# A change to a kernel

A Trainium2 kernel in Tile. Each change is traced through the code before it is run; then its result is given, and at the end why.

## The inputs

The reference program's inputs, by name, type and shape:

~~~text
x: float32 [16, 128, 32, 32]
L0_conv_gn_weight: float32 [128]
L0_conv_gn_bias: float32 [128]
L0_conv_w_qkv: float32 [384, 128]
L0_conv_w_out: float32 [128, 128]
L0_conv_b_out: float32 [128]
L0_ffn_sigma: float32 [16]
L0_ffn_phi: float32 [4096, 16]
L0_ffn_M_u: float32 [4, 3, 128, 128]
L0_ffn_M_phi_plus: float32 [4, 16, 128, 128]
L0_ffn_M_phi_minus: float32 [4, 16, 128, 128]
L0_ffn_log_weights: float32 [4]
L0_ffn_gumbel: float32 [4]
L1_conv_w1: float32 [128, 128, 3, 3]
L1_conv_w2: float32 [128, 128, 3, 3]
L1_conv_gamma1: float32 [128]
L1_conv_beta1: float32 [128]
L1_conv_mean1: float32 [128]
L1_conv_var1: float32 [128]
L1_conv_gamma2: float32 [128]
L1_conv_beta2: float32 [128]
L1_conv_mean2: float32 [128]
L1_conv_var2: float32 [128]
L1_ffn_gate_w: float32 [64, 128]
L1_ffn_gate_b: float32 [64]
L1_ffn_weight1: float32 [64, 129, 512]
L1_ffn_weight2: float32 [64, 513, 128]
~~~

## The kernel

This version passes the check below. Parts that the changes do not touch are left out, as marked.

~~~python
from contextlib import ExitStack
import concourse.bass as bass
import concourse.tile as tile
from concourse import mybir
from concourse.masks import make_identity
from concourse._compat import with_exitstack
F32 = mybir.dt.float32
AF = mybir.ActivationFunctionType
ALU = mybir.AluOpType
AX = mybir.AxisListType
PSUM = bass.MemoryType.PSUM
P = 128
B, C, H, W = 16, 128, 32, 32
N = H * W
NT = N // 128
HALF = 512
HEADS, DH = 4, 32
# ... lines 18 to 31 stand in the diff
MB = 8
E, HID = 64, 512
NHC = HID // P
TOPK = 8
NPAIR = B // 2
EG = 4
CG = 2 * B
HP = H + 2
(V_GNW, V_GNB, V_BOUT, V_G1, V_B1, V_M1, V_V1, V_G2, V_B2, V_M2, V_V2) = range(11)
@with_exitstack
def metaformer_kernel(ctx: ExitStack, tc: tile.TileContext, io: dict, out: bass.AP):
    nc = tc.nc
    xs = io["x"].rearrange("b c h w -> b c (h w)")
    outs = out.rearrange("b c h w -> b c (h w)")
    const = ctx.enter_context(tc.tile_pool(name="const", bufs=1))
    ident = const.tile([P, P], F32, name="ident")
# ... lines 48 to 58 left out
    xt = {}
# ... lines 60 to 82 left out
    def token_norm(dst, src, m, r):
        for j in range(NT):
            nc.vector.tensor_scalar(
                dst[:, j, :], src[:, j, :], m[:, j : j + 1], r[:, j : j + 1],
                ALU.subtract, ALU.mult,
            )
    def token_norm_act(work, dst, src, m, r):
        nm = work.tile([P, NT], F32, name="nm", tag="nm")
        nc.vector.scalar_tensor_tensor(nm, m, -1.0, r, ALU.mult, ALU.mult)
        for j in range(NT):
            nc.scalar.activation(
                dst[:, j, :], src[:, j, :], AF.Identity,
                bias=nm[:, j : j + 1], scale=r[:, j : j + 1],
            )
# ... lines 97 to 102 stand in the diff
    def interleave(sample, depth=2, every=5, beside=None):
        live, b, step = [], 0, 0
        while live or b < B:
            if b < B and len(live) < depth and step % every == 0:
                live.append(sample(b))
                b += 1
            step += 1
            for g in list(live):
                if next(g, live) is live:
                    live.remove(g)
            if beside is not None:
                next(beside, None)
# ... lines 115 to 128 stand in the diff
        soft = lconst.tile([P, NF], F32, name="soft")
        nc.vector.tensor_tensor(soft, lw[:, 0, :], lw[:, 1, :], ALU.add)
        st = lconst.tile([P, 8], F32, name="st")
        nc.vector.tensor_reduce(st[:, 0:1], soft, AX.X, ALU.max, negate=True)
        nc.scalar.activation(soft, soft, AF.Exp, bias=st[:, 0:1], accum_out=st[:, 1:2])
        nc.vector.reciprocal(st[:, 2:3], st[:, 1:2])
        nc.vector.tensor_scalar(soft, soft, st[:, 2:3], None, ALU.mult)
        nc.vector.tensor_reduce(st[:, 3:4], soft, AX.X, ALU.max)
        hard = lconst.tile([P, NF], F32, name="hard")
        nc.vector.tensor_scalar(hard, soft, st[:, 3:4], None, ALU.is_ge)
        nc.vector.memset(st[:, 4:5], 1.0)
        for i in range(NF):
            h = hard[:, i : i + 1]
            nc.vector.tensor_tensor(h, h, st[:, 4:5], ALU.mult)
            nc.vector.tensor_tensor(st[:, 4:5], st[:, 4:5], h, ALU.subtract)
# ... lines 144 to 150 stand in the diff
        sig = lconst.tile([P, 1], F32, name="sig")
        nc.sync.dma_start(sig, io["sigma"])
        nc.scalar.activation(sig, sig, AF.Sqrt)
        nc.scalar.activation(sig, sig, AF.Sqrt)
# ... lines 155 to 169 stand in the diff
            for b in range(2):
                load(b)
            wqk = aconst.tile([P, 2 * C], F32, name="wqk")
            nc.gpsimd.dma_start(wqk, io["w_qk"])
            wv = aconst.tile([P, C], F32, name="wv")
            nc.gpsimd.dma_start(wv, io["w_v"])
            wout = aconst.tile([P, C], F32, name="wout")
            nc.gpsimd.dma_start(wout, io["w_out"])
            mask = aconst.tile([P, P], F32, name="mask")
            nc.vector.memset(mask, 0.0)
            for h in range(HEADS):
                s = slice(h * DH, (h + 1) * DH)
                nc.vector.memset(mask[s, s], 1.0)
            mu = aconst.tile([P, NF, KU, C], F32, name="mu")
            nc.gpsimd.dma_start(mu, io["M_u"])
            nc.vector.tensor_scalar(mu[:, 0], mu[:, 0], wmix[:, 0:1], None, ALU.mult)
            for i in range(1, NF):
                nc.vector.scalar_tensor_tensor(
                    mu[:, i], mu[:, i], wmix[:, i : i + 1], mu[:, i - 1], ALU.mult, ALU.add
                )
            def big():
                return ps.tile([P, N], F32, name="big", tag="big", bufs=3)
            def attention(b):
                if b + 2 < B:
                    load(b + 2)
                xb = xt[b]
                pt = big().rearrange("p (j c) -> p j c", c=C)
                transpose_in(pt, xb)
                tok = work.tile([P, NT, C], F32, name="tok", tag="tok", bufs=3)
# ... lines 199 to 205 stand in the diff
                nc.vector.tensor_reduce(gt[:, NT:], gt[:, :NT], AX.X, ALU.add)
                yield
                pg = ps.tile([P, 1], F32, name="pg", tag="s")
                nc.tensor.matmul(pg, avg, gt[:, NT:], start=True, stop=True)
                ga = work.tile([P, 3], F32, name="ga", tag="ga")
# ... lines 211 to 216 stand in the diff
                nc.scalar.activation(xn, px, AF.Identity, bias=vec(V_GNB), scale=ga[:, 2:3])
                yield
                pk = big().rearrange("p (g d) -> p g d", d=DH)
                pkt = pk.rearrange("p (j h) d -> p j (h d)", h=HEADS)
                for j in range(NT):
# ... lines 222 to 225 left out
                ke = work.tile([P, NT * HEADS, DH], F32, name="ke", tag="ke")
                ket = ke.rearrange("p (j h) d -> p j (h d)", h=HEADS)
                ks = work.tile([P, 2, NT * HEADS], F32, name="ks", tag="ks")
                nc.vector.tensor_reduce(ks[:, 0, :], pk, AX.X, ALU.max)
                nc.vector.tensor_tensor(
                    ke, pk, ks[:, 0, :].unsqueeze(2).to_broadcast([P, NT * HEADS, DH]), ALU.subtract
# ... lines 232 to 248 left out
                pt = big().rearrange("p (j c) -> p j c", c=C)
# ... lines 250 to 262 left out
                yield
                pw = ps.tile([P, P], F32, name="pw", tag="s")
                nc.tensor.matmul(pw, cx, wout, start=True, stop=True)
                wy = work.tile([P, P], F32, name="wy", tag="wy")
                nc.vector.tensor_copy(wy, pw)
                yield
                pw = ps.tile([P, P], F32, name="pw", tag="s")
                nc.tensor.matmul(pw, wv, wy, start=True, stop=True)
                wt = work.tile([P, P], F32, name="wt", tag="wt")
                nc.vector.tensor_copy(wt, pw)
                yield
                py = big()
                for hf in range(2):
                    cs = slice(hf * HALF, (hf + 1) * HALF)
                    nc.tensor.matmul(py[:, cs], wt, xn[:, cs], start=True, stop=True)
# ... lines 278 to 286 stand in the diff
                token_norm_act(work, ub, ub, m, r)
                yield
# ... lines 289 to 295 stand in the diff
                    for tap in range(KU):
                        a = max(lo, tap)
                        nc.tensor.matmul(
                            pa[:, a:hi], mu[:, NF - 1 - si, tap, :], u[:, a - tap : hi - tap],
                            start=(tap == 0), stop=(tap == KU - 1),
                        )
                    if si == 2:
                        yield
                nc.vector.tensor_tensor(xb, pa, xb, ALU.add)
                nc.sync.dma_start(xd[b], xb)
            def filters():
                nc.sync.dma_start(wf, io["wf"])
                for m in range(EPR // MB):
                    es = slice(m * MB, (m + 1) * MB)
                    for i in range(NF):
                        mi = setup.tile([P, MB, C], F32, name="mi", tag="mi")
                        nc.sync.dma_start(mi, io["M_phi"][i, :, es, :])
                        yield
                        yield
                        if i == 0:
                            nc.vector.tensor_scalar(mst[:, es, :], mi, coef[:, 0:1], None, ALU.mult)
                        else:
# ... lines 318 to 489 stand in the diff
        es = slice(g * EG, (g + 1) * EG)
        w1t = pool.tile([P, EG, HID], F32, name="w1t", tag="w1t")
        nc.sync.dma_start(w1t, w1[es, 0:C, :].rearrange("e d h -> d e h"))
        w2t = pool.tile([P, EG, NHC, C], F32, name="w2t", tag="w2t")
        nc.sync.dma_start(
            w2t.rearrange("p e c o -> p e (c o)"),
            w2[es, 0:HID, :].rearrange("e (p c) o -> p e (c o)", c=NHC),
        )
        expert_weights[g] = w1t, w2t
    with ExitStack() as c1:
# ... lines 500 to 505 stand in the diff
            nc.sync.dma_start(cwn, io[f"w{n + 1}"])
            cw.append(cwn)
        gw = cconst.tile([P, E], F32, name="gw")
        nc.sync.dma_start(gw, io["gate_w"])
        gb = cconst.tile([P, 1], F32, name="gb")
        for j in range(2):
            nc.sync.dma_start(gb[j * E : (j + 1) * E, :], io["gate_b"])
            nc.sync.dma_start(b2[j * E : (j + 1) * E, :], w2[:, HID, :])
        nc.sync.dma_start(b1, w1[:, C, :])
        bn = cconst.tile([P, 2, 2], F32, name="bn")
        for n, (g_, b_, m_, v_) in enumerate(((V_G1, V_B1, V_M1, V_V1), (V_G2, V_B2, V_M2, V_V2))):
            sc, sh = bn[:, n, 0:1], bn[:, n, 1:2]
            nc.scalar.activation(sc, vec(v_), AF.Sqrt, bias=eps5)
            nc.vector.reciprocal(sc, sc)
            nc.vector.tensor_tensor(sc, sc, vec(g_), ALU.mult)
# ... lines 521 to 523 left out
        for n in range(2):
            for i in range(2):
                pt = cconst.tile([P, HP, HP], F32, name=f"pad{n}{i}", tag=f"pad{n}{i}")
                nc.gpsimd.memset(pt, 0.0)
                pad[n].append(pt)
        def rows(t, hf):
            return t[:, 1 + hf * 16 : 1 + hf * 16 + 16, 1 : 1 + W]
        def conv(src, wt, hf):
            pc = ps.tile([P, 16, W], F32, name="pcv", tag="cv", bufs=3)
            for tap in range(9):
                dy, dx = divmod(tap, 3)
                nc.tensor.matmul(
                    pc, wt[:, tap, :],
                    src[:, hf * 16 + dy : hf * 16 + dy + 16, dx : dx + W],
                    start=(tap == 0), stop=(tap == 8),
                )
            return pc
        def big():
# ... lines 542 to 553 stand in the diff
            nc.scalar.copy(tok, pt)
            m, q, r = token_stats(work, pt, 1e-6)
            yield
            token_norm(tok, tok, m, r)
            yield
            px = big()
            transpose_out(px, tok)
            nc.scalar.copy(p1[:, 1 : 1 + H, 1 : 1 + W], px.rearrange("p (h w) -> p h w", w=W))
            yield
            for hf in range(2):
                pc = conv(p1, cw[0], hf)
                nc.scalar.activation(
                    rows(p2, hf), pc, AF.Relu, bias=bn[:, 0, 1:2], scale=bn[:, 0, 0:1]
                )
                yield
# ... lines 569 to 578 left out
            pt = tokens(big())
# ... lines 580 to 587 left out
            pu = big()
# ... lines 589 to 592 left out
            if j == 0:
                lgs[pr] = work.tile([P, N], F32, name="lg", tag="lg")
            lg = lgs[pr]
            js = slice(j * E, (j + 1) * E)
            pl = big()
            for hf in range(2):
                cs = slice(hf * HALF, (hf + 1) * HALF)
# ... lines 600 to 603 left out
            yield
            top = work.tile([P, TOPK], F32, name="top", tag="top")
            nc.vector.max(top, lg)
            lr = work.tile([P, N], F32, name="lr", tag="lr", bufs=1)
            nc.vector.match_replace(lr, top, lg, -3.0e38)
            nc.vector.tensor_tensor(lr, lg, lr, ALU.not_equal)
            ss = work.tile([P, 3], F32, name="ss", tag="ss")
            nc.vector.tensor_scalar(ss[:, 0:1], top[:, 0:1], -1.0, None, ALU.mult)
# ... lines 612 to 620 stand in the diff
            gtt = work.tile([P, NT, P], F32, name="gtt", tag="lr", bufs=1)
            nc.scalar.copy(gtt, pg)
            yield
            pp = ps.tile([P, C], F32, name="pp", tag="s", bufs=1)
            for i in range(NT):
                for jj in range(2):
                    es = slice(jj * E, (jj + 1) * E)
                    nc.tensor.matmul(
                        pp[es, :], gtt[:, i, es], toks[b - 1 + jj][:, i, :],
                        start=(i == 0), stop=(i == NT - 1), skip_group_check=True,
                    )
            pl = work.tile([P, C], F32, name="pl", tag="pl")
            nc.vector.tensor_copy(pl, pp)
            yield
            pp = ps.tile([P, P], F32, name="ppt", tag="s", bufs=1)
            nc.tensor.transpose(pp, pl, ident)
# ... lines 637 to 643 stand in the diff
    ed = edram.tile([E, CG, C], F32, name="ed")
# ... lines 645 to 651 stand in the diff
            ph = ps.tile([P, HID], F32, name="ph", tag="ph")
            for i in range(EG):
                e = g * EG + i
                nc.tensor.matmul(
                    ph[i * CG : (i + 1) * CG, :],
                    pooled[:, e : e + 2, :].rearrange("p e b -> p (e b)"), w1t[:, i, :],
                    start=True, stop=False, skip_group_check=True,
                )
            for i in range(EG):
                e = g * EG + i
                nc.tensor.matmul(
                    ph[i * CG : (i + 1) * CG, :], ident[0:E, e : e + 1].to_broadcast([E, CG]), b1,
                    start=False, stop=True, skip_group_check=True,
                )
            hs = work.tile([P, HID], F32, name="hs", tag="hs")
            nc.scalar.activation(hs, ph, AF.Gelu)
            return hs
        def output(g, hs):
            w2t = expert_weights[g][1]
            hv = hs.rearrange("q (p c) -> q c p", c=NHC)
            pt = ps.tile([P, NHC, P], F32, name="pht", tag="pht")
            for c in range(NHC):
                nc.tensor.transpose(pt[:, c, :], hv[:, c, :], ident)
            ht = work.tile([P, NHC, P], F32, name="ht", tag="ht")
            nc.vector.tensor_copy(ht, pt)
            po = ps.tile([P, C], F32, name="peo", tag="peo")
            for c in range(NHC):
                for i in range(EG):
                    cg = slice(i * CG, (i + 1) * CG)
                    nc.tensor.matmul(
                        po[cg, :], ht[:, c, cg], w2t[:, i, c, :],
                        start=(c == 0), stop=(c == NHC - 1), skip_group_check=True,
                    )
            og = work.tile([P, C], F32, name="og", tag="og")
            nc.vector.tensor_copy(og, po)
# ... lines 687 to 701 stand in the diff
            nc.sync.dma_start(
                ob[j * E : (j + 1) * E],
                ed[:, :B, :].rearrange("e (q j) o -> j e q o", j=2)[j],
            )
        nc.vector.tensor_tensor(ob, ob, b2.unsqueeze(1).to_broadcast([P, NPAIR, C]), ALU.add)
    with ExitStack() as f1:
        ps = f1.enter_context(tc.tile_pool(name="fps", bufs=4, space=PSUM))
        for pr in range(NPAIR):
            py = [ps.tile([P, N], F32, name=f"pfy{j}", tag="pfy") for j in range(2)]
            for hf in range(2):
                cs = slice(hf * HALF, (hf + 1) * HALF)
                for j in range(2):
                    js = slice(j * E, (j + 1) * E)
                    nc.tensor.matmul(
                        py[j][:, cs], ob[js, pr, :], gates[pr][js, cs], start=True, stop=True
# ... lines 717 to 721 left out
def layout(inputs):
    import numpy as np
    f = {k: np.asarray(v) for k, v in inputs.items()}
    a = {
# ... lines 726 to 729 left out
        "sigma": np.tile(f["L0_ffn_sigma"], P // K).reshape(P, 1),
# ... lines 731 to 735 left out
        "w1": f["L1_conv_w1"].transpose(1, 2, 3, 0).reshape(C, 9, C),
        "w2": f["L1_conv_w2"].transpose(1, 2, 3, 0).reshape(C, 9, C),
        "gate_w": f["L1_ffn_gate_w"].T,
        "gate_b": f["L1_ffn_gate_b"].reshape(E, 1),
        "weight1": f["L1_ffn_weight1"],
        "weight2": f["L1_ffn_weight2"],
        "vecs": np.stack(
# ... lines 743 to 746 left out
                    "L1_conv_gamma1", "L1_conv_beta1", "L1_conv_mean1", "L1_conv_var1",
                    "L1_conv_gamma2", "L1_conv_beta2", "L1_conv_mean2", "L1_conv_var2",
                )
            ],
# ... lines 751 to 770 stand in the diff
    from concourse.bass_utils import run_bass_kernel_spmd as _run
    nc = _bacc.Bacc("TRN2", target_bir_lowering=False, num_devices=1)
    arrays, io = {}, {}
    for name, a in layout(inputs).items():
        arrays[f"in_{name}"] = a
        io[name] = nc.dram_tensor(
            f"in_{name}", a.shape, mybir.dt.from_np(a.dtype), kind="ExternalInput"
        ).ap()
    out = nc.dram_tensor("out_0", (B, C, H, W), F32, kind="ExternalOutput").ap()
    with tile.TileContext(nc) as tc:
        metaformer_kernel(tc, io, out)
    r = _run(nc, [arrays], core_ids=[0])
    return r.results[0]["out_0"]
~~~

## The check

Each version is built for the chip and then run in the instruction-level simulator with its race detector on. The run must end, and the outputs must be finite and agree with the reference within bounds. A version can fail by a data race, a semaphore race, a deadlock, NaN or inf, wrong values, a read of memory that it has not written, or a refusal by the build. The simulator fills memory that was never written with NaN and refuses most reads of bytes that still belong to an earlier tile. Tile gives a tile its slot at its first write; tiles of one tag take their slots in the order in which the code first writes them, while other ready work may be reordered; a deadlock over slots is found when the kernel is built.

## Change 1, to the kernel above

~~~diff
--- before.py
+++ after.py
@@ -18,14 +18,12 @@
 SCALE = DH ** -0.5
 K, KU, NF = 16, 3, 4
 SEGS = [(0, 128), (128, 256), (256, 512), (512, 1024)]
-L = 256
-NBLK = N // L
+NQ = 8
+NM = NQ // 2
 NCH = 16
 JL = 8
-CB = 2 * JL
-CW = 2 * CB
-NQ = 4
-QC = NCH // NQ
+CW = 2 * NM * 2 * JL
+ROT = 0.5 ** 0.5
 KR = 2 * K
 RG = P // KR
 EPR = P // RG
@@ -97,6 +95,9 @@
     def transpose_in(pt, src):
         for j in range(NT):
             nc.tensor.transpose(pt[:, j, :], src[:, j * P : (j + 1) * P], ident)
+    def transpose_in_classes(pt, src):
+        for q in range(NQ):
+            nc.tensor.transpose(pt[:, q, :], src.rearrange("c (s q) -> c q s", q=NQ)[:, q], ident)
     def transpose_out(pt, src):
         for j in range(NT):
             nc.tensor.transpose(pt[:, j * P : (j + 1) * P], src[:, j, :], ident)
@@ -115,14 +116,13 @@
         if beside is not None:
             for _ in beside:
                 pass
+    dram = ctx.enter_context(tc.tile_pool(name="dram", bufs=1, space=bass.MemoryType.DRAM))
+    seg = const.tile([P, NF], F32, name="seg")
     with ExitStack() as l0:
-        dram = l0.enter_context(tc.tile_pool(name="dram", bufs=1, space=bass.MemoryType.DRAM))
         lconst = l0.enter_context(tc.tile_pool(name="lconst", bufs=1))
-        u0 = l0.enter_context(ExitStack())
-        upool = u0.enter_context(tc.tile_pool(name="upool", bufs=1, side="right"))
         xd = [dram.tile([P, N], F32, name=f"xd{b}", tag=f"xd{b}") for b in range(B)]
-        vd = [dram.tile([P, CB, NBLK, 3, B], F32, name=f"vd{c}", tag=f"vd{c}") for c in range(NCH)]
-        yd = [dram.tile([P, P, C], F32, name=f"yd{jh}", tag=f"yd{jh}") for jh in range(2)]
+        vd = dram.tile([B, P, NCH, CW], F32, name="vd", tag="vd")
+        yd = dram.tile([2 * NM, P, 2, B, C], F32, name="yd", tag="yd")
         lw = lconst.tile([P, 2, NF], F32, name="lw")
         nc.sync.dma_start(lw[:, 0, :], bass.AP(io["log_weights"].tensor, 0, [[0, P], [1, NF]]))
         nc.sync.dma_start(lw[:, 1, :], bass.AP(io["gumbel"].tensor, 0, [[0, P], [1, NF]]))
@@ -144,7 +144,6 @@
         wmix = lconst.tile([P, NF], F32, name="wmix")
         nc.vector.tensor_tensor(wmix, hard, soft, ALU.subtract)
         nc.vector.tensor_tensor(wmix, wmix, soft, ALU.add)
-        seg = lconst.tile([P, NF], F32, name="seg")
         nc.vector.tensor_copy(seg[:, 0:1], hard[:, 0:1])
         for i in range(1, NF):
             nc.vector.tensor_tensor(seg[:, i : i + 1], seg[:, i - 1 : i], hard[:, i : i + 1], ALU.add)
@@ -155,15 +154,64 @@
         coef = lconst.tile([P, NF], F32, name="coef")
         nc.vector.tensor_scalar(coef, wmix, sig, None, ALU.mult)
         mst = lconst.tile([P, EPR, C], F32, name="mst")
-        ph = lconst.tile([P, NBLK, NCH, CW], F32, name="ph")
-        wf = upool.tile([P, 2, NCH, CW], F32, name="wf")
-        utok = {}
+        ph = lconst.tile([P, NCH, CW], F32, name="ph")
         with ExitStack() as a0:
             aconst = a0.enter_context(tc.tile_pool(name="aconst", bufs=1))
             xpool = a0.enter_context(tc.tile_pool(name="xpool", bufs=6))
             setup = a0.enter_context(tc.tile_pool(name="setup", bufs=2))
             work = a0.enter_context(tc.tile_pool(name="awork", bufs=2))
             ps = a0.enter_context(tc.tile_pool(name="aps", bufs=2, space=PSUM))
+            wf = aconst.tile([P, NQ, 2 * P], F32, name="wf")
+            wfm = aconst.tile([P, NQ // 2, 2 * P], F32, name="wfm")
+            def class_values(parity, values):
+                pe = big().rearrange("p (i w) -> p i w", i=NM)
+                for i, q in enumerate((0, 2, 4, 6)):
+                    values(q + parity, pe[:, i])
+                t = work.tile([P, 2, 2 * P], F32, name="et", tag="et")
+                nc.scalar.copy(t, pe[:, 2:])
+                ab = work.tile([P, 2, 2, 2, P], F32, name=f"ab{parity}", tag=f"ab{parity}")
+                a, b = (ab[:, i].rearrange("p q r j -> p q (r j)") for i in range(2))
+                nc.vector.tensor_tensor(a, pe[:, :2], t, ALU.add)
+                if parity:
+                    ts = work.tile([P, 2, 2 * P], F32, name="ets", tag="ets")
+                    nc.scalar.mul(ts, pe[:, 2:], ROT)
+                    nc.vector.scalar_tensor_tensor(
+                        b.rearrange("p q w -> p (q w)"),
+                        pe[:, :2].rearrange("p q w -> p (q w)"), ROT,
+                        ts.rearrange("p q w -> p (q w)"), ALU.mult, ALU.subtract,
+                    )
+                else:
+                    nc.vector.tensor_tensor(b, pe[:, :2], t, ALU.subtract)
+                return ab
+            def butterflies(eng, ab, out, parity):
+                def dst(m, r):
+                    return out[:, :, parity, m, r, :]
+                def pair(m):
+                    return out[:, :, parity, m].rearrange("p c r j -> p r c j")
+                def split(t):
+                    return t.rearrange("p (c j) -> p c j", j=JL)
+                def split2(t):
+                    return t.rearrange("p r (c j) -> p r c j", j=JL)
+                a0, a2, b0, b2 = ab[:, 0, 0], ab[:, 0, 1], ab[:, 1, 0], ab[:, 1, 1]
+                eng.tensor_tensor(pair(0), split2(a0), split2(a2), ALU.add)
+                if parity == 0:
+                    eng.tensor_tensor(pair(2), split2(a0), split2(a2), ALU.subtract)
+                    for m, r, op in ((1, 0, ALU.add), (1, 1, ALU.subtract),
+                                     (3, 0, ALU.subtract), (3, 1, ALU.add)):
+                        eng.tensor_tensor(dst(m, r), split(b0[:, r]), split(b2[:, 1 - r]), op)
+                    return
+                eng.tensor_tensor(dst(2, 0), split(a0[:, 1]), split(a2[:, 1]), ALU.subtract)
+                eng.tensor_tensor(dst(2, 1), split(a2[:, 0]), split(a0[:, 0]), ALU.subtract)
+                sd = work.tile([P, 2, 2, P], F32, name="sd", tag="sd")
+                eng.tensor_tensor(sd[:, 0], ab[:, 1, :, 0], ab[:, 1, :, 1], ALU.add)
+                eng.tensor_tensor(sd[:, 1], ab[:, 1, :, 1], ab[:, 1, :, 0], ALU.subtract)
+                s1, s3, d1, d3 = (split(sd[:, i, q]) for i in range(2) for q in range(2))
+                eng.tensor_tensor(dst(1, 0), s1, d3, ALU.add)
+                eng.tensor_tensor(dst(1, 1), d1, s3, ALU.subtract)
+                eng.tensor_tensor(dst(3, 0), d1, s3, ALU.add)
+                eng.tensor_tensor(dst(3, 1), d3, s1, ALU.subtract)
+            def spectrum_tile():
+                return work.tile([P, NCH, 2, NM, 2, JL], F32, name="xf", tag="xf")
             def load(b):
                 xt[b] = xpool.tile([P, N], F32, name=f"x{b}", tag="x")
                 nc.sync.dma_start(xt[b], xs[b])
@@ -199,7 +247,7 @@
                 nc.scalar.copy(tok, pt)
                 m, q, r = token_stats(work, pt, 1e-6)
                 yield
-                token_norm(tok, tok, m, r)
+                token_norm_act(work, tok, tok, m, r)
                 gt = work.tile([P, NT + 1], F32, name="gt", tag="gt")
                 nc.vector.scalar_tensor_tensor(gt[:, :NT], q, 1.0 / C, r, ALU.mult, ALU.mult)
                 nc.vector.tensor_tensor(gt[:, :NT], gt[:, :NT], r, ALU.mult)
@@ -211,6 +259,7 @@
                 nc.vector.tensor_scalar(ga[:, 0:1], pg, 1.0 / NT, 1e-5, ALU.mult, ALU.add)
                 rsqrt(ga[:, 1:2], ga[:, 0:1], ga[:, 2:3])
                 nc.gpsimd.tensor_tensor(ga[:, 2:3], ga[:, 1:2], vec(V_GNW), ALU.mult)
+                yield
                 px = big()
                 transpose_out(px, tok)
                 xn = work.tile([P, N], F32, name="xn", tag="xn", bufs=3)
@@ -278,9 +327,8 @@
                 nc.vector.scalar_tensor_tensor(xb, py, vec(V_BOUT), xb, ALU.add, ALU.add)
                 yield
                 pt = big().rearrange("p (j c) -> p j c", c=C)
-                transpose_in(pt, xb)
-                ub = upool.tile([P, NT, C], F32, name=f"ut{b}", tag=f"ut{b}")
-                utok[b] = ub
+                transpose_in_classes(pt, xb)
+                ub = work.tile([P, NT, C], F32, name="ub", tag="ub")
                 nc.scalar.copy(ub, pt)
                 m, q, r = token_stats(work, pt, 1e-5)
                 yield
@@ -289,7 +337,24 @@
                 pu = big()
                 transpose_out(pu, ub)
                 u = work.tile([P, N], F32, name="u", tag="u")
-                nc.scalar.copy(u, pu)
+                nc.scalar.copy(
+                    u.rearrange("p (s q) -> p q s", q=NQ), pu.rearrange("p (q s) -> p q s", q=NQ)
+                )
+                yield
+                xf = spectrum_tile()
+                for parity in range(2):
+                    ab = class_values(
+                        parity,
+                        lambda q, dst: nc.tensor.matmul(
+                            dst, ub[:, q, :], wf[:, q, :], start=True, stop=True
+                        ),
+                    )
+                    butterflies(nc.vector if parity else nc.gpsimd, ab, xf, parity)
+                    yield
+                nc.sync.dma_start(
+                    vd[b].rearrange("p c w -> p (c w)"),
+                    xf.rearrange("p c x m r j -> p (c x m r j)"),
+                )
                 yield
                 pa = big()
                 for si, (lo, hi) in enumerate(SEGS):
@@ -318,172 +383,112 @@
                             nc.vector.scalar_tensor_tensor(
                                 mst[:, es, :], mi, coef[:, i : i + 1], mst[:, es, :], ALU.mult, ALU.add
                             )
-                wfm = setup.tile([P, 2, NCH, CW], F32, name="wfm", tag="wfm", bufs=1)
-                nc.sync.dma_start(wfm, io["wfm"])
-                for p in range(NBLK):
-                    phi = setup.tile([P, 2, 2, P], F32, name="phi", tag="phi")
-                    nc.sync.dma_start(phi, io["phi"][:, p])
+                nc.vector.tensor_scalar(wfm, wf[:, 1::2, :], -1.0, None, ALU.mult)
+                phi = setup.tile([P, NQ, 2, P], F32, name="phi", tag="phi", bufs=1)
+                nc.sync.dma_start(phi, io["phi"])
+                yield
+                def values(q, dst):
+                    for sgn in range(2):
+                        w = wfm[:, q // 2, :] if sgn and q % 2 else wf[:, q, :]
+                        nc.tensor.matmul(
+                            dst, phi[:, q, sgn, :], w, start=(sgn == 0), stop=(sgn == 1)
+                        )
+                xf = spectrum_tile()
+                for parity in range(2):
+                    butterflies(nc.vector, class_values(parity, values), xf, parity)
                     yield
-                    yield
-                    pp = ps.tile([P, NCH, CW], F32, name="pph", tag="s")
-                    for h in range(2):
-                        for sgn, w in enumerate((wf, wfm)):
-                            nc.tensor.matmul(
-                                pp, phi[:, h, sgn, :], w[:, h], start=(h == 0 and sgn == 0),
-                                stop=(h == 1 and sgn == 1),
-                            )
-                    nc.scalar.copy(ph[:, p], pp)
-            interleave(attention, 4, 4, filters())
-        wi = l0.enter_context(tc.tile_pool(name="wipool", bufs=1)).tile(
-            [P, 3, 2, 2, L], F32, name="wi"
-        )
-        nc.sync.dma_start(wi[:, 0], io["wi"])
-        for v, s in ((2, 3), (1, 2)):
-            nc.vector.tensor_scalar(wi[:, v], wi[:, 0], seg[:, NF - 1 - s : NF - s], None, ALU.mult)
-        nc.vector.tensor_scalar(
-            wi[:, 0, :, :, P:], wi[:, 0, :, :, P:], seg[:, NF - 2 : NF - 1], None, ALU.mult
-        )
-        with ExitStack() as f0:
-            vpool = f0.enter_context(tc.tile_pool(name="vpool", bufs=2))
-            psu = f0.enter_context(tc.tile_pool(name="psu", bufs=3, space=PSUM))
-            raw = []
-            for i in range(2):
-                r = vpool.tile([P, NBLK, QC, 2, CB], F32, name=f"raw{i}", tag=f"raw{i}", bufs=1)
-                nc.gpsimd.memset(r, 0.0)
-                raw.append(r)
-            for q in range(NQ):
-                v = vpool.tile([P, QC, CB, NBLK, 3, B], F32, name="v", tag="v")
-                for b in range(B):
-                    pu = psu.tile([P, NBLK, QC, 2, CB], F32, name="pu", tag="pu")
-                    for n in range(NBLK):
-                        for h in range(2):
-                            nc.tensor.matmul(
-                                pu[:, n].rearrange("p c r j -> p (c r j)"),
-                                utok[b][:, 2 * n + h, :],
-                                wf[:, h, q * QC : (q + 1) * QC, :].rearrange("p c w -> p (c w)"),
-                                start=(h == 0), stop=(h == 1),
-                            )
-                    r = raw[b % 2]
-                    nc.scalar.copy(r[:, 1:], pu[:, : NBLK - 1])
-                    vb = v.rearrange("p c j n k b -> p n c j k b")[:, :, :, :, :, b]
-                    nc.vector.tensor_tensor(
-                        vb[:, :, :, :, 1], pu[:, :, :, 0, :], r[:, :, :, 1, :], ALU.subtract
-                    )
-                    nc.vector.tensor_tensor(
-                        vb[:, :, :, :, 2], pu[:, :, :, 1, :], r[:, :, :, 0, :], ALU.add
-                    )
-                    nc.scalar.mul(vb[:, :, :, :, 0], vb[:, :, :, :, 2], -1.0)
-                for cl in range(QC):
-                    nc.sync.dma_start(vd[q * QC + cl], v[:, cl])
-        u0.close()
+                half = CW // 2
+                e, o = (xf[:, :, i].rearrange("p c m r j -> p c (m r j)") for i in range(2))
+                nc.vector.tensor_tensor(ph[:, :, :half], e, o, ALU.add)
+                nc.vector.tensor_tensor(ph[:, :, half:], e, o, ALU.subtract)
+            interleave(attention, 5, 4, filters())
         with ExitStack() as g0:
             gpl = g0.enter_context(tc.tile_pool(name="gpl", bufs=2))
             cpl = g0.enter_context(tc.tile_pool(name="cpl", bufs=2))
-            psg = g0.enter_context(tc.tile_pool(name="psg", bufs=1, space=PSUM))
-            psy = g0.enter_context(tc.tile_pool(name="psy", bufs=4, space=PSUM))
+            psg = g0.enter_context(tc.tile_pool(name="psg", bufs=6, space=PSUM))
+            psy = g0.enter_context(tc.tile_pool(name="psy", bufs=2, space=PSUM))
             gs, vs = {}, {}
             NB = EPR // 4
             def begin(c):
-                gs[c] = gpl.tile([P, NBLK, 2, CB, C], F32, name="g", tag="g")
-                vs[c] = cpl.tile([P, CB, NBLK, 3, B], F32, name="vc", tag="vc")
-                nc.sync.dma_start(vs[c], vd[c])
+                gs[c] = gpl.tile([P, CW, C], F32, name="g", tag="g")
+                xc = cpl.tile([P, B, 2, NM, 2, JL], F32, name="xc", tag="xc", bufs=1)
+                nc.sync.dma_start(
+                    xc.rearrange("p b x m r j -> p b (x m r j)"),
+                    vd.rearrange("b p c w -> p b c w")[:, :, c, :],
+                )
+                v = cpl.tile([P, 2 * NM * JL, 3, B], F32, name="v", tag="v")
+                vs[c] = v
+                vv = v.rearrange("p (x m j) k b -> p x k b m j", x=2, m=NM)
+                for r in range(2):
+                    for x, op in enumerate((ALU.add, ALU.subtract)):
+                        nc.gpsimd.tensor_tensor(
+                            vv[:, x, 1 + r], xc[:, :, 0, :, r, :], xc[:, :, 1, :, r, :], op
+                        )
+                nc.gpsimd.tensor_scalar(v[:, :, 0, :], v[:, :, 2, :], -1.0, None, ALU.mult)
             def generate(c, q):
-                pg = [psg.tile([P, 2, 4, NBLK, CW], F32, name=f"pg{i}", tag=f"pg{i}") for i in range(2)]
+                pg = [psg.tile([P, 4, CW], F32, name="pg", tag="pg") for r in range(RG)]
                 for i in range(4):
                     for r in range(RG):
                         rs = slice(r * KR, (r + 1) * KR)
                         nc.tensor.matmul(
-                            pg[r // 2][:, r % 2, i], mst[rs, 4 * q + i, :], ph[rs, :, c, :],
-                            start=True, stop=True,
+                            pg[r][:, i], mst[rs, 4 * q + i, :], ph[rs, c, :], start=True, stop=True,
                         )
-                gv = gs[c].rearrange("p n r j (g q i) -> p q (n r j) g i", g=RG, q=NB)[:, q]
-                for i in range(2):
-                    src = pg[i].rearrange("p g i n w -> p (n w) g i")
-                    dst = gv[:, :, 2 * i : 2 * i + 2, :]
-                    if i == 0:
+                for r in range(RG):
+                    dst = gs[c].rearrange("p w (g q i) -> p g q w i", g=RG, q=NB)[:, r, q]
+                    src = pg[r].rearrange("p i w -> p w i")
+                    if r % 2:
+                        nc.vector.tensor_copy(dst, src)
+                    else:
                         nc.scalar.copy(dst, src)
-                    else:
-                        nc.vector.tensor_copy(dst, src)
-            def multiply(c, k, py, fresh):
+            def multiply(c, m, x, py, fresh):
                 g, v = gs[c], vs[c]
-                queues = [[] for _ in range(NBLK)]
-                for jh in range(2):
-                    for n in range(NBLK):
-                        grp = NBLK - 1 - n if jh else n
-                        jj = jh * JL + k
-                        out = py[grp * 2 * B : (grp + 1) * 2 * B, k % 2, jh, :]
-                        for p in range(n + 1):
-                            for ri in range(2):
-                                queues[grp].append((
-                                    out,
-                                    v[:, jj, n - p, 1 - ri : 3 - ri, :].rearrange("p k b -> p (k b)"),
-                                    g[:, p, ri, jj, :],
-                                    p == 0 and ri == 0, p == n and ri == 1,
-                                ))
-                for step in range(len(queues[0])):
-                    for grp in range(NBLK):
-                        out, lhs, rhs, first, last = queues[grp][step]
-                        st = grp not in fresh
-                        fresh.add(grp)
-                        nc.tensor.matmul(
-                            out, lhs, rhs, start=st, stop=last, skip_group_check=True,
-                        )
+                for kl in range(JL // RG):
+                    for ri in range(2):
+                        for grp in range(RG):
+                            jl = RG * kl + grp
+                            rows = slice(grp * 2 * B, (grp + 1) * 2 * B)
+                            nc.tensor.matmul(
+                                py[rows, x, kl, :],
+                                v[:, (x * NM + m) * JL + jl, 1 - ri : 3 - ri, :]
+                                .rearrange("p k b -> p (k b)"),
+                                g[:, ((x * NM + m) * 2 + ri) * JL + jl, :],
+                                start=(grp not in fresh), stop=(ri == 1), skip_group_check=True,
+                            )
+                            fresh.add(grp)
             begin(0)
             for q in range(NB):
                 generate(0, q)
             for c in range(NCH):
                 if c + 1 < NCH:
                     begin(c + 1)
-                ys = cpl.tile([P, 2, JL, C], F32, name="ys", tag="ys")
-                for k in range(JL):
-                    if c + 1 < NCH:
-                        generate(c + 1, k)
-                    if k % 2 == 0:
-                        py = psy.tile([P, 2, 2, C], F32, name="py", tag="py")
-                        fresh = set()
-                    multiply(c, k, py, fresh)
-                    if k % 2 == 1:
-                        dst = ys[:, :, k - 1 : k + 1, :].rearrange("p h k e -> p k h e")
-                        if k % 4 == 1:
-                            nc.scalar.copy(dst, py)
-                        else:
-                            nc.vector.tensor_copy(dst, py)
-                for jh in range(2):
+                ys = cpl.tile([P, 2, NM, JL // RG, C], F32, name="ys", tag="ys")
+                for m in range(NM):
+                    py = psy.tile([P, 2, JL // RG, C], F32, name="py", tag="py")
+                    fresh = set()
+                    for x in range(2):
+                        if c + 1 < NCH:
+                            generate(c + 1, 2 * m + x)
+                        multiply(c, m, x, py, fresh)
+                    t = cpl.tile([P, 2, JL // RG, C], F32, name="yt", tag="yt")
+                    if m % 2:
+                        nc.vector.tensor_copy(t, py)
+                    else:
+                        nc.scalar.copy(t, py)
+                    nc.gpsimd.tensor_tensor(ys[:, 0, m], t[:, 0], t[:, 1], ALU.add)
+                    nc.gpsimd.tensor_tensor(ys[:, 1, m], t[:, 0], t[:, 1], ALU.subtract)
+                for kl in range(JL // RG):
+                    j0 = c * JL + kl * RG
                     nc.sync.dma_start(
-                        yd[jh][c * JL : (c + 1) * JL].rearrange("j p e -> p j e"), ys[:, jh]
+                        yd[:, j0 : j0 + RG].rearrange("x g r b e -> (g r b) x e"),
+                        ys.rearrange("p x m k e -> p k (x m) e")[:, kl],
                     )
-        xpool = ctx.enter_context(tc.tile_pool(name="xpool2", bufs=1, side="right"))
-        with ExitStack() as i0:
-            ypl = i0.enter_context(tc.tile_pool(name="ypl", bufs=3))
-            psi = i0.enter_context(tc.tile_pool(name="psi", bufs=3, space=PSUM))
-            for b in range(B):
-                xt[b] = xpool.tile([P, N], F32, name=f"x{b}", tag=f"x{b}")
-                nc.sync.dma_start(xt[b], xd[b])
-            for b in range(B):
-                yt = ypl.tile([P, 2, NBLK, 2, C], F32, name="yt", tag="yt")
-                for jh in range(2):
-                    nc.sync.dma_start(
-                        yt[:, jh],
-                        yd[jh].rearrange("j (n r b) e -> j b n r e", n=NBLK, r=2)[:, b],
-                    )
-                px = psi.tile([P, N], F32, name="px", tag="px")
-                for n in range(NBLK):
-                    for jh in range(2):
-                        for ri in range(2):
-                            nc.tensor.matmul(
-                                px[:, n * L : (n + 1) * L],
-                                yt[:, jh, NBLK - 1 - n if jh else n, ri, :],
-                                wi[:, min(n, 2), jh, ri, :],
-                                start=(jh == 0 and ri == 0), stop=(jh == 1 and ri == 1),
-                            )
-                nc.vector.tensor_tensor(xt[b], px, xt[b], ALU.add)
+    xpool = ctx.enter_context(tc.tile_pool(name="xpool2", bufs=1, side="right"))
     gpool = ctx.enter_context(tc.tile_pool(name="gpool", bufs=1))
-    gates = []
+    gd = [dram.tile([P, N], F32, name=f"gd{pr}", tag=f"gd{pr}") for pr in range(NPAIR)]
     pooled = gpool.tile([P, E + 1, B], F32, name="pooled")
     nc.vector.memset(pooled[:, E, :], 0.0)
     b1 = gpool.tile([E, HID], F32, name="b1")
     b2 = gpool.tile([P, C], F32, name="b2")
-    wexp = ctx.enter_context(tc.tile_pool(name="wexp", bufs=1))
     w1, w2 = io["weight1"], io["weight2"]
     expert_weights = {}
     def load_experts(pool, g):
@@ -500,6 +505,11 @@
         cconst = c1.enter_context(tc.tile_pool(name="cconst", bufs=1))
         work = c1.enter_context(tc.tile_pool(name="cwork", bufs=2))
         ps = c1.enter_context(tc.tile_pool(name="cps", bufs=2, space=PSUM))
+        wi = cconst.tile([P, NQ, 2, P], F32, name="wi")
+        nc.sync.dma_start(wi, io["wi"])
+        for si, (lo, hi) in enumerate(SEGS[1:], 1):
+            w = wi[:, :, :, lo // NQ : hi // NQ]
+            nc.vector.tensor_scalar(w, w, seg[:, NF - 1 - si : NF - si], None, ALU.mult)
         cw = []
         for n in range(2):
             cwn = cconst.tile([P, 9, C], F32, name=f"cw{n}", tag=f"cw{n}")
@@ -542,12 +552,73 @@
             return ps.tile([P, N], F32, name="big", tag="big", bufs=2)
         def tokens(t):
             return t.rearrange("p (j c) -> p j c", c=C)
+        yts = {}
+        def load(b):
+            xt[b] = xpool.tile([P, N], F32, name=f"x{b}", tag=f"x{b}")
+            nc.sync.dma_start(xt[b], xd[b])
+            yts[b] = work.tile([P, 2, NM, 2, C], F32, name="y", tag="y")
+            for r in range(2):
+                nc.sync.dma_start(
+                    yts[b].rearrange("p x m r e -> p r (x m) e")[:, r],
+                    yd.rearrange("x j r b e -> b r j x e")[b, r],
+                )
+        def classes(z, y):
+            def flat(t):
+                return t.rearrange("p r e -> p (r e)")
+            g = nc.gpsimd
+            a = y[:, 0].rearrange("p m r e -> p m (r e)")
+            zf = z.rearrange("p q r e -> p q (r e)")
+            g.tensor_tensor(zf[:, 1:4:2], a[:, :2], a[:, 2:], ALU.add)
+            g.tensor_tensor(zf[:, 5:8:2], a[:, :2], a[:, 2:], ALU.subtract)
+            g.tensor_tensor(zf[:, 0], zf[:, 1], zf[:, 3], ALU.add)
+            g.tensor_tensor(zf[:, 4], zf[:, 1], zf[:, 3], ALU.subtract)
+            for q, r, op in ((2, 0, ALU.subtract), (2, 1, ALU.add),
+                             (6, 0, ALU.add), (6, 1, ALU.subtract)):
+                g.tensor_tensor(z[:, q, r], z[:, 5, r], z[:, 7, 1 - r], op)
+            v = nc.vector
+            b = y[:, 1]
+            t = work.tile([P, 2, 2, C], F32, name="zc", tag="zc", bufs=1)
+            for i, r, op in ((0, 0, ALU.subtract), (0, 1, ALU.add),
+                             (1, 0, ALU.add), (1, 1, ALU.subtract)):
+                v.tensor_tensor(t[:, i, r], b[:, 0, r], b[:, 2, 1 - r], op)
+            sd = work.tile([P, 2, 2, C], F32, name="zs", tag="zs", bufs=1)
+            v.tensor_tensor(sd[:, 0], b[:, 1::2, 0], b[:, 1::2, 1], ALU.add)
+            v.tensor_tensor(sd[:, 1], b[:, 1::2, 0], b[:, 1::2, 1], ALU.subtract)
+            d = work.tile([P, 2, 2, C], F32, name="zd", tag="zd", bufs=1)
+            v.tensor_tensor(d[:, 0, 0], sd[:, 1, 0], sd[:, 0, 1], ALU.subtract)
+            v.tensor_tensor(d[:, 0, 1], sd[:, 0, 0], sd[:, 1, 1], ALU.add)
+            v.tensor_tensor(d[:, 1, 0], sd[:, 1, 0], sd[:, 0, 1], ALU.add)
+            v.tensor_tensor(d[:, 1, 1], sd[:, 0, 0], sd[:, 1, 1], ALU.subtract)
+            for q, sc in ((1, ROT), (5, -ROT)):
+                v.scalar_tensor_tensor(
+                    zf[:, q], flat(d[:, 0]), sc, flat(t[:, 0]), ALU.mult, ALU.add
+                )
+            for q, r, sc in ((3, 0, -ROT), (3, 1, ROT), (7, 0, ROT), (7, 1, -ROT)):
+                v.scalar_tensor_tensor(
+                    z[:, q, r], d[:, 1, 1 - r], sc, t[:, 1, r], ALU.mult, ALU.add
+                )
+        load(0)
         toks = {}
         lgs = {}
         def convolve_and_route(b):
-            xb = xt[b]
             pr, j = divmod(b, 2)
             p1, p2 = pad[0][b % 2], pad[1][b % 2]
+            if b + 1 < B:
+                load(b + 1)
+            xb = xt[b]
+            z = work.tile([P, NQ, 2, C], F32, name="z", tag="z", bufs=1)
+            classes(z, yts.pop(b))
+            yield
+            px = big()
+            for q in range(NQ):
+                for r in range(2):
+                    nc.tensor.matmul(
+                        px[:, q * P : (q + 1) * P], z[:, q, r, :], wi[:, q, r, :],
+                        start=(r == 0), stop=(r == 1),
+                    )
+            xv = xb.rearrange("p (s q) -> p q s", q=NQ)
+            nc.vector.tensor_tensor(xv, px.rearrange("p (q s) -> p q s", q=NQ), xv, ALU.add)
+            yield
             pt = tokens(big())
             transpose_in(pt, xb)
             tok = work.tile([P, NT, C], F32, name="tok", tag="tok")
@@ -612,9 +683,9 @@
             nc.scalar.activation(lg, lg, AF.Exp, bias=ss[:, 0:1], accum_out=ss[:, 1:2])
             yield
             nc.vector.reciprocal(ss[:, 2:3], ss[:, 1:2])
-            gt = gpool.tile([P, N], F32, name=f"gt{pr}", tag=f"gt{pr}")
-            gates.append(gt)
+            gt = work.tile([P, N], F32, name="gt", tag="gt")
             nc.vector.scalar_tensor_tensor(gt, lg, ss[:, 2:3], lr, ALU.mult, ALU.mult)
+            nc.sync.dma_start(gd[pr], gt)
             yield
             pg = tokens(big())
             transpose_in(pg, gt)
@@ -637,7 +708,6 @@
             nc.vector.tensor_copy(
                 pooled[:, :E, 2 * pr : 2 * pr + 2], pp.rearrange("p (j e) -> p e j", j=2)
             )
-        load_experts(wexp, 0)
         interleave(convolve_and_route, 4, 4)
     epool = ctx.enter_context(tc.tile_pool(name="epool", bufs=1))
     edram = ctx.enter_context(tc.tile_pool(name="edram", bufs=1, space=bass.MemoryType.DRAM))
@@ -645,7 +715,7 @@
     ob = epool.tile([P, NPAIR, C], F32, name="ob")
     with ExitStack() as e1:
         work = e1.enter_context(tc.tile_pool(name="ework", bufs=2))
-        wexp2 = e1.enter_context(tc.tile_pool(name="wexp2", bufs=4))
+        wexp2 = e1.enter_context(tc.tile_pool(name="wexp2", bufs=5))
         ps = e1.enter_context(tc.tile_pool(name="eps", bufs=2, space=PSUM))
         def hidden(g):
             w1t = expert_weights[g][0]
@@ -687,15 +757,20 @@
             nc.gpsimd.dma_start(
                 ed[g * EG : (g + 1) * EG].rearrange("e b o -> (e b) o"), og
             )
-        for g in range(1, 5):
+        for g in range(5):
             load_experts(wexp2, g)
+        gates = []
+        for pr in range(NPAIR):
+            gt = epool.tile([P, N], F32, name=f"gt{pr}", tag=f"gt{pr}")
+            nc.sync.dma_start(gt, gd[pr])
+            gates.append(gt)
         last = None
         for g in range(E // EG):
             hs = hidden(g)
             if last is not None:
                 output(g - 1, last)
                 if g + 4 < E // EG:
-                    load_experts(wexp if (g + 4) % 5 == 0 else wexp2, g + 4)
+                    load_experts(wexp2, g + 4)
             last = hs
         output(E // EG - 1, last)
         for j in range(2):
@@ -751,20 +826,16 @@
             axis=1,
         ),
     }
-    taps = f["L0_ffn_phi"][:N].reshape(NBLK, 2, P, K).transpose(2, 0, 1, 3)
-    phi = np.zeros((P, NBLK, 2, 2, RG, 2, K), np.float32)
-    for s in range(2):
-        phi[:, :, :, s, :, s, :] = taps[:, :, :, None, :]
-    a["phi"] = phi.reshape(P, NBLK, 2, 2, P)
-    j = np.arange(L).reshape(2, NCH, JL).transpose(1, 0, 2).reshape(NCH, CB)
-    t = np.arange(L).reshape(2, P).T
-    ang = 2 * np.pi * ((t[:, :, None, None] * (4 * j + 1)) % (4 * L)) / (4 * L)
-    wf = np.stack([np.cos(ang), -np.sin(ang)], 3).reshape(P, 2, NCH, CW)
-    a["wf"] = wf.astype(np.float32)
-    a["wfm"] = (wf * np.where(np.arange(P) % 2, -1, 1)[:, None, None, None]).astype(np.float32)
-    j, t = np.arange(L).reshape(2, P).T, np.arange(L)
-    ang = 2 * np.pi * (((4 * j[:, :, None] + 1) * t) % (4 * L)) / (4 * L)
-    a["wi"] = (np.stack([np.cos(ang), -np.sin(ang)], 2) / L).astype(np.float32)
+    taps = f["L0_ffn_phi"][:N].reshape(P, NQ, K)
+    phi = np.zeros((P, NQ, 2, RG, 2, K), np.float32)
+    for i in range(2):
+        phi[:, :, i, :, i, :] = taps[:, :, None, :]
+    a["phi"] = phi.reshape(P, NQ, 2, P)
+    j, t = np.arange(P), np.arange(N).reshape(P, NQ)
+    ang = 2 * np.pi * ((t[:, :, None] * (4 * j + 1)) % (4 * N)) / (4 * N)
+    a["wf"] = np.concatenate([np.cos(ang), -np.sin(ang)], 2).astype(np.float32)
+    ang = ang.transpose(2, 1, 0)
+    a["wi"] = (np.stack([np.cos(ang), -np.sin(ang)], 2) / N).astype(np.float32)
     return {k: np.ascontiguousarray(v) for k, v in a.items()}
 def kernel(**inputs):
     import concourse.bacc as _bacc
~~~

### Trace

**Step 1. Hunks in order.**
- Constants: L, NBLK, CB, QC go; NQ=8, NM=4, CW=2·4·2·8=128, ROT.
- `transpose_in_classes`: strided transposes into a two-bank tile.
- `dram` moves to ctx, `seg` to const; `vd` and `yd` become single DRAM tiles; `upool` goes.
- a0: `wf`, `wfm`, tags et, ets, ab0, ab1, sd, xf; butterflies on Vector and GpSimd.
- attention: a yield, tag ub, `vd[b]` stores; depth 5.
- filters: `phi`, `values`, `ph` in the new layout.
- g0: psg 6 banks, psy 2; new begin, generate, multiply.
- Inverse moves into c1: `wi`, `load`, `classes`, tags y, z, zc, zs, zd.
- Gates go through `gd`; wexp merges into wexp2 (bufs=5); layout is rewritten.

**Step 2. Forward math.** With t=8s+q and frequency j+128m, the extra phase is e^{-iπqm/4}. Even classes: `a`=(F0+F4, F2+F6), `b`=(F0−F4, F2−F6). For m=1, b0−i·b2 gives real b0r+b2i and imaginary b0i−b2r, the (1,0,ADD) and (1,1,SUB) entries. m=3 flips both. Odd m=2 is −i(a0−a2): real a0i−a2i, imaginary a2r−a0r, as written. Odd m=1, with s=r+i and d=i−r: real s1+d3, imaginary d1−s3. Odd m=3: d1+s3 and d3−s1. All agree. m+4 negates the odd part, which `begin` does with add and subtract for x=0, 1.

**Step 3. Forward shapes and banks.** `pe[:, i]` is 256 fp32, two per bank, so each matmul stays in one bank. In `values` each start/stop pair closes before its bank neighbour starts. PSUM is read by Scalar and Vector only; GpSimd gets `ab` and `xf`, both SBUF. Each Vector operation takes one PSUM tensor, since `t` and `ts` are SBUF. `split2(a0)` and `pair(0)` are both [P,2,16,8]. For filters, sign 1 needs (−1)^t = (−1)^q, supplied by `w = wfm[:, q // 2, :] if sgn and q % 2`, and wfm row q//2 is class q. Layout's `phi[:, :, i, :, i, :]` matches.

**Step 4. Is `wf` written before use?** `filters()` issues `nc.sync.dma_start(wf, io["wf"])` on its first `next`, in interleave step 0. attention(0) reaches its `wf` matmul many yields later. The write is traced first.

**Step 5. Slots in a0.** Attentions start at least 4 steps apart. ub is written at relative step 0 and last read at 4; u spans 2 to 7; xf spans 3 to 5. Two buffers hold each. The filters' xf spans about three steps, so two are open at most. et, ab and sd close inside one step. For x: attention b+4 issues `load(b + 2)` for x(b+6) while x(b) may be alive, seven names on six slots. Is that a cycle? The blocked DMA feeds only attention b+6, not started until b ends, and the remainder of b needs only tiles of b to b+4. Other ready work proceeds, so it closes. PSUM: big 3×2 plus s 2 is 8 banks.

**Step 6. a0 space.** Removed: upool 64+4 KiB, old wfm 4, phi 4. Added: wf 8, wfm 4, phi 8, ub 8, et 4, ets 4, ab 16, sd 4, xf 16: 72 against 76. ph stays 8 KiB. Smaller than before.

**Step 7. g0 space in bytes.** g 2·65536=131072; xc 8192; v 2·12288=24576; ys 2·8192=16384; yt 2·2048=4096: 184320. mst 16384 and ph 8192 bring 208896. Small lconst tiles add about 200. The const pool (ident 512, vectors, seg; some lines left out) is likely near 1.3 KB, giving about 210400 against about 212800. It fits unless the const tiles exceed about 3.7 KB.

**Step 8. generate and multiply.** `pg` [P,4,128] is one bank; four row groups write four different banks, as the row-tile rule in the Trainium skill's PSUM page requires. Six plus two banks is 8. q=2m+x runs 0 to 7=NB−1. For py, the first matmul of each grp (x=0, kl=0, ri=0) has start=True and clears its quadrant's bits. At kl=1 or x=1, ri=0 finds clear bits and overwrites; ri=1 accumulates. `fresh` is renewed for each py tile. The zero region is bank × quadrant, so the four groups do not disturb each other. Slices `1 - ri : 3 - ri` give (Re,Im)·gr, then (−Im,Re)·gi: a complex product. The g index ((x·4+m)·2+ri)·8+jl matches ph's order x m r j.

**Step 9. DRAM indexing.** Store for c=0, kl=1: j0=4, partitions (g r b) with strides 4096, 2048, 128, so they merge to 128 rows. jl=4+grp matches. c=15, kl=1 ends at j=127. x·NM+m runs over 8. All of `yd` is written. The load `[b, r]` yields [j, 8, e] against `p r (x m) e`. `vd[:, :, c, :]` is p b w, 3-D. `vd`, `yd`, `xd` and `gd` are Tile DRAM tiles in a pool open until the end, so their dependencies are tracked.

**Step 10. Inverse math.** Even: z1=a0+a2, z3=a1+a3, z5=a0−a2, z7=a1−a3; z0 and z4 follow; z2=z5+i·z7 has real z5r−z7i; z6 is the mirror. The odd scratch is then overwritten by Vector after GpSimd reads it, a tracked order. Odd: t0=b0+i·b2, t1=b0−i·b2. d0=(1+i)b1+(−1+i)b3 has real D1−S3 and imaginary S1+D3, as coded. q=3 has real −S1+D3 = −`d[:,1,1]`, imaginary D1+S3. q=7 negates. `wi` is [j,q,2,s], over N. The phase gives x^N=−i, so the real part is the causal convolution. Segment cuts 16, 32, 64 = lo/8, with seg indices 2, 1, 0 as before.

**Step 11. c1 slots and space.** y bufs=2: y(b+1) is filled, then y(b) read and released. z bufs=1 spans one yield against a spacing of 4. `px` is consumed in its own step. Removed: gates 32 and wexp 16 KiB; added: wi 8, y 16, z 8, zc/zs/zd 6, gt 8, totalling 46. PSUM is unchanged. `xv` is updated in place element by element.

**Step 12. Experts and names.** Groups 0 to 4 fill five slots; group 5 loads after output(0) releases slot 0. e1 totals roughly 197 KiB. Both `load` and `big` are rebound only after their earlier users finish. No printed line uses L, NBLK, CB or QC. `u` is restored by (q s) to (s q), so the tap matmuls see time order.

**Step 13. Weighing.** No fault was found. The riskiest new access is py's shared-bank accumulation across x and kl, closed by `start=(grp not in fresh)`. Next come the g0 space margin and the seventh x tile. The forecast is a pass.

Verdict before the run: it passes the check (chance of passing: 84 in 100).

### Result

The version passed the check. It also gave the right result on a Trainium2 chip.

## Why change 1 passed

A near version failed with a data race:

~~~text
PsumBankConflict: PSUM bank conflict (core 0): PE WRITE(pg_4118) and the earlier PE WRITE(pg_4118) both use PSUM bank 0, partitions 0-31, and nothing orders them: the earlier instruction is PE instruction #1345 and engine PE is only synchronized with PE instructions through #1344. PSUM collision: two Tensor Engine matmuls from different row tiles (stationary operands at SBUF partitions 0 and 32, tiling mode 32x128) write the same PSUM bank quadrant (partitions 0-127 and 0-127) without ordering. The PE array runs different row tiles of one tiling mode concurrently; on trn2 this is NRT error 1004 (PSUM_COLLISION) at 4 or more fp32 columns per matmul and silently wrong sums at 1-2 columns.
[cut]
~~~

From that version to this one (the hunks that bear on the fault; 3 others are left out):

~~~diff
--- before.py
+++ after.py
@@ -401,12 +402,12 @@
                 nc.vector.tensor_tensor(ph[:, :, :half], e, o, ALU.add)
                 nc.vector.tensor_tensor(ph[:, :, half:], e, o, ALU.subtract)
-            interleave(attention, 4, 4, filters())
+            interleave(attention, 5, 4, filters())
         with ExitStack() as g0:
             gpl = g0.enter_context(tc.tile_pool(name="gpl", bufs=2))
             cpl = g0.enter_context(tc.tile_pool(name="cpl", bufs=2))
-            psg = g0.enter_context(tc.tile_pool(name="psg", bufs=3, space=PSUM))
+            psg = g0.enter_context(tc.tile_pool(name="psg", bufs=6, space=PSUM))
             psy = g0.enter_context(tc.tile_pool(name="psy", bufs=2, space=PSUM))
             gs, vs = {}, {}
-            NB = EPR // 2
+            NB = EPR // 4
             def begin(c):
                 gs[c] = gpl.tile([P, CW, C], F32, name="g", tag="g")
@@ -426,17 +427,18 @@
                 nc.gpsimd.tensor_scalar(v[:, :, 0, :], v[:, :, 2, :], -1.0, None, ALU.mult)
             def generate(c, q):
-                pg = psg.tile([P, RG, 2, CW], F32, name="pg", tag="pg")
-                for i in range(2):
+                pg = [psg.tile([P, 4, CW], F32, name="pg", tag="pg") for r in range(RG)]
+                for i in range(4):
                     for r in range(RG):
                         rs = slice(r * KR, (r + 1) * KR)
                         nc.tensor.matmul(
-                            pg[:, r, i], mst[rs, 2 * q + i, :], ph[rs, c, :], start=True, stop=True,
+                            pg[r][:, i], mst[rs, 4 * q + i, :], ph[rs, c, :], start=True, stop=True,
                         )
-                dst = gs[c].rearrange("p w (g q i) -> p q w g i", g=RG, q=NB)[:, q]
-                src = pg.rearrange("p g i w -> p w g i")
-                if q % 2:
-                    nc.vector.tensor_copy(dst, src)
-                else:
-                    nc.scalar.copy(dst, src)
+                for r in range(RG):
+                    dst = gs[c].rearrange("p w (g q i) -> p g q w i", g=RG, q=NB)[:, r, q]
+                    src = pg[r].rearrange("p i w -> p w i")
+                    if r % 2:
+                        nc.vector.tensor_copy(dst, src)
+                    else:
+                        nc.scalar.copy(dst, src)
             def multiply(c, m, x, py, fresh):
                 g, v = gs[c], vs[c]
~~~

The riskiest place is `generate`. Its four matmuls read stationary operands `mst[rs, ...]` at partitions 0, 32, 64 and 96, so they are four row tiles, each writing all 128 output partitions. The PSUM page says that different row tiles may not write one bank at the same time, and Tile gives two TensorE instructions only queue order.

The passing version keeps them apart with `pg = [psg.tile([P, 4, CW], F32, name="pg", tag="pg") for r in range(RG)]`. One tile is 4·128·4 = 2048 bytes, exactly one bank, so each row group has its own. A reused slot waits for the copy out of it.

The near version had one `psg.tile([P, RG, 2, CW], ...)` of 4096 bytes, two banks. `pg[:, r, i]` put r=0 and r=1 in the first bank and r=2 and r=3 in the second. The message names exactly that: both writes on `pg_4118`, bank 0, row tiles at partitions 0 and 32, ordered by nothing. That pair is r=0 and r=1.

In `multiply` the four groups share a bank, but they contract over all 128 partitions and write different quadrants. `start=(grp not in fresh)` clears each quadrant once per `py` tile.

The trace in hindsight. The forecast was right. Step 8 decided it: one bank per `pg` tile, four row groups in four banks, tied to the row-tile rule. The recounts agree: 72 against 76 KiB in a0, 208896 bytes for the listed g0 tiles and `mst`/`ph`, and 46 against 48 KiB in c1.

Step 13 ranked `py` as the riskiest access, while the near failure lay in `pg`, which step 8 had already closed.

Step 7 rested on left-out const tiles, with about 3900 bytes left for the const pool and the small lconst tiles; the build settles that they fit. Step 5 closed the seventh x name by letting other work proceed; the pass settles that no slot cycle arises.

To carry over. When matmuls slice a stationary operand at partitions 0, 32, 64 and 96 and are regrouped in PSUM tiles, compute the byte offset of each row group's output and check that no two row groups share a 2 KiB bank in the same quadrants.
